# A change to a kernel

A Trainium2 kernel in Tile for eight cores. Each change is traced through the code before it is run; then its result is given, and at the end why.

## The inputs

From the reference program:

~~~python
kernel_name = 'mk_conv_attn_hybrid_d2_conv_nchw512_r4_6087c5'
~~~

The reference program's inputs, by name, type and shape, before any split over the cores:

~~~text
x: bfloat16 [32, 128, 32, 32]
L0_conv_gn_w: bfloat16 [128]
L0_conv_gn_b: bfloat16 [128]
L0_conv_qkv_w: bfloat16 [384, 128]
L0_conv_qkv_b: bfloat16 [384]
L0_conv_proj_w: bfloat16 [128, 128]
L0_conv_proj_b: bfloat16 [128]
L1_attn_in_proj_w: bfloat16 [384, 128]
L1_attn_in_proj_b: bfloat16 [384]
L1_attn_out_w: bfloat16 [128, 128]
L1_attn_out_b: bfloat16 [128]
L1_attn_ln1_g: bfloat16 [128]
L1_attn_ln1_b: bfloat16 [128]
L1_attn_w1: bfloat16 [512, 128]
L1_attn_b1: bfloat16 [512]
L1_attn_w2: bfloat16 [128, 512]
L1_attn_b2: bfloat16 [128]
L1_attn_ln2_g: bfloat16 [128]
L1_attn_ln2_b: bfloat16 [128]
L1_ffn_kernel: bfloat16 [128, 128]
L1_ffn_bias: bfloat16 [128]
L1_ffn_input_scale: bfloat16 [1]
L1_ffn_kernel_scale: bfloat16 [1]
L1_ffn_output_grad_scale: bfloat16 [1]
~~~

## The kernel

This version passes the check below.

~~~python
import numpy as np
import ml_dtypes
from concourse import mybir
import concourse.bass as bass
from concourse.libnrt import ArmIdentity, get_dma_mask_from_physical
F32 = mybir.dt.float32
BF = mybir.dt.bfloat16
U16 = mybir.dt.uint16
A = mybir.AluOpType
AF = mybir.ActivationFunctionType
ET = mybir.EngineType
AX = mybir.AxisListType
NB = 4
CH = 512
def input_shard_spec():
    return {"x": (("core_a", "core_b", "hbm"), None, None, None)}
GAP = 2
LIVE = 8
PACE = 3
def _const_arrays():
    bf = ml_dtypes.bfloat16
    ident = np.eye(128, dtype=np.float32)
    cen = ident - 1.0 / 128
    sel = np.zeros((128, 2, 32), np.float32)
    for s in range(2):
        sel[:, s, 16 * s:16 * s + 16] = 1.0 / 128
    sc = np.zeros((128, 8), np.float32)
    for g in range(8):
        sc[16 * g, g] = 1.0
    cb = np.concatenate([ident, cen, sel.reshape(128, 64), sc], axis=1).astype(bf)
    grp = np.kron(np.eye(32), np.full((4, 4), 0.25)).astype(np.float32)
    c = np.arange(128)
    me = (((c >> 4) & 1) == 0).astype(np.float32)
    cf = np.concatenate([grp, me[:, None], 1 - me[:, None]], axis=1).astype(np.float32)
    return cb, cf
class Model:
    def __init__(self):
        self.e = {"pe": 0.0, "act": 0.0, "dve": 0.0, "pool": 0.0}
        self.t = 0.0
        self.out = 0.0
        self.slots = {"G": [0.0] * 4, "S": [0.0] * 2}
        self.used = []
        self.lat = 0
    def begin(self, t):
        self.t = self.out = t
        self.used = []
    def slot(self, kind):
        q = self.slots[kind]
        f = q.pop(0)
        f = f if f < 1e11 else self.e["pe"] + 900
        q.append(1e12)
        self.e["pe"] = max(self.e["pe"], f)
        self.used.append((kind, q, len(q) - 1))
    def pe(self, cost):
        self.e["pe"] = max(self.e["pe"], self.t) + cost
    def op(self, eng, cost, after="pe"):
        t0 = max(self.t, self.e["pe"] + 170) if after == "pe" else self.out
        self.e[eng] = max(self.e[eng], t0) + cost
        self.out = max(self.out, self.e[eng] + 60)
    def fin(self, eng, cost):
        return max(self.e[eng], max(self.t, self.e["pe"] + 170)) + cost
    def end(self):
        self.out = max(self.out, self.e["pe"])
        for k, q in self.slots.items():
            for i, v in enumerate(q):
                if v == 1e12:
                    q[i] = self.out
        return self.out
def kernel(tc, ins, outs):
    nc = tc.nc
    out = outs[0]
    PS = bass.MemoryType.PSUM
    arms = {ArmIdentity(k, n=128).logical: ArmIdentity(k, n=128) for k in range(128)}
    cb_np, cf_np = _const_arrays()
    cb_d = nc.inline_tensor(cb_np, name="cst_bf")
    cf_d = nc.inline_tensor(cf_np, name="cst_f")
    M = Model()
    from contextlib import ExitStack
    with ExitStack() as es:
        P = lambda name, bufs, **k: es.enter_context(tc.tile_pool(name=name, bufs=bufs, **k))
        wp = P("wp", 1)
        big = P("big", 3)
        wk = P("wk", 2)
        sm = P("sm", 4)
        psS = P("psS", 2, space=PS)
        psG = P("psG", 4, space=PS)
        V, S, T, GP = nc.vector, nc.scalar, nc.tensor, nc.gpsimd
        def G(shape=(128, 512), dt=F32):
            M.slot("G")
            return psG.tile(list(shape), dt, tag="G", name="g")
        def GS():
            M.slot("S")
            return psS.tile([128, 2, 512], F32, tag="S", name="s")
        def mm(o, l, r, start=True, stop=True):
            n = 1
            for d in r.shape[1:]:
                n *= d
            M.pe(max(25, n * 0.515))
            T.matmul(o, l, r, start=start, stop=stop)
        def tr(o, i):
            M.pe(66)
            T.transpose(o, i, ident)
        def evac(o, p, bias=None, relu=False):
            n = 1
            for d in o.shape[1:]:
                n *= d
            ca, cd = 50 + .83 * n + (94 if bias is not None else 0), 64 + 1.04 * n + (60 if bias is not None else 0)
            if M.fin("act", ca) <= M.fin("dve", cd):
                M.op("act", ca)
                if bias is None:
                    S.copy(o, p)
                else:
                    S.activation(o, p, AF.Relu if relu else AF.Identity, bias=bias)
            else:
                M.op("dve", cd)
                if bias is None:
                    V.tensor_copy(o, p)
                elif relu:
                    V.tensor_scalar(o, p, bias, 0.0, A.add, A.max)
                else:
                    V.tensor_scalar(o, p, bias, None, A.add)
        def tt(o, a, b, op, pool_bias=0):
            fp = max(M.e["pool"], M.out) + 1110
            fd = max(M.e["dve"], M.out) + 360 + pool_bias
            if fp < fd:
                M.op("pool", 1110, "out")
                GP.tensor_tensor(o, a, b, op)
            else:
                M.op("dve", 360, "out")
                V.tensor_tensor(o, a, b, op)
        def evac_sq(z, zsq, p, bias):
            lat = M.lat
            n = 512
            d0 = M.fin("dve", 660)
            a0 = M.fin("act", 571)
            aa = M.fin("act", 1142)
            ab = max(a0, d0)
            if ab + (500 - lat) < min(max(M.e["pool"], min(a0, d0) + 60) + 1110, max(M.e["dve"], min(a0, d0) + 60) + 360 + 500 - lat):
                M.op("dve", 660)
                V.tensor_scalar(z, p, bias, None, A.add)
                M.op("act", 571)
                S.activation(zsq, p, AF.Square, bias=bias)
            else:
                evac(z, p, bias)
                tt(zsq, z, z, A.mult, 500 - lat)
        S.preload_act_table_set("natural_log_exp_and_others")
        xs = [wp.tile([128, 1024], BF, name=f"xs{b}") for b in range(NB)]
        cb = wp.tile([128, 328], BF, name="cb")
        cf = wp.tile([128, 130], F32, name="cf")
        wqkv = wp.tile([128, 3, 128], BF, name="wqkv")
        rows0 = wp.tile([32, 128], BF, name="rows0")
        rows1 = wp.tile([32, 128], BF, name="rows1")
        V.memset(rows0[:], 0.0)
        V.memset(rows1[:], 0.0)
        wpr = wp.tile([128, 128], BF, name="wpr")
        xv = [ins["x"][b].rearrange("c h w -> c (h w)") for b in range(NB)]
        nc.sync.dma_start(out=xs[0][:, 0:512], in_=xv[0][:, 0:512])
        nc.scalar.dma_start(out=xs[0][:, 512:1024], in_=xv[0][:, 512:1024])
        nc.sync.dma_start(out=wqkv[:], in_=ins["L0_conv_qkv_w"].rearrange("(t o) c -> o t c", t=3))
        nc.scalar.dma_start(out=cf[:], in_=cf_d[:])
        ri = {}
        def load_rows(tile, src, engs):
            r0 = 0
            for i, (nm, n) in enumerate(src):
                ri[nm] = r0
                engs[i % len(engs)].dma_start(out=tile[r0:r0 + n, :], in_=ins[nm].rearrange("(t c) -> t c", t=n))
                r0 += n
        load_rows(rows0, [("L0_conv_gn_w", 1), ("L0_conv_gn_b", 1), ("L0_conv_qkv_b", 3), ("L0_conv_proj_b", 1)], [nc.gpsimd])
        nc.sync.dma_start(out=cb[:], in_=cb_d[:])
        nc.scalar.dma_start(out=wpr[:], in_=ins["L0_conv_proj_w"][:, :])
        win = wp.tile([128, 3, 128], BF, name="win")
        wo = wp.tile([128, 128], BF, name="wo")
        w1 = wp.tile([128, 4, 128], BF, name="w1")
        w2 = wp.tile([128, 512], BF, name="w2")
        wf = wp.tile([128, 128], BF, name="wf")
        scb = wp.tile([128, 2], BF, name="scb")
        nc.sync.dma_start(out=win[:], in_=ins["L1_attn_in_proj_w"].rearrange("(t o) c -> o t c", t=3))
        load_rows(rows1, [("L1_attn_in_proj_b", 3), ("L1_attn_out_b", 1), ("L1_attn_ln1_g", 1), ("L1_attn_ln1_b", 1),
                          ("L1_attn_b1", 4), ("L1_attn_b2", 1), ("L1_attn_ln2_g", 1), ("L1_attn_ln2_b", 1), ("L1_ffn_bias", 1)],
                  [nc.gpsimd, nc.sync])
        nc.sync.dma_start(out=wo[:], in_=ins["L1_attn_out_w"][:, :])
        nc.sync.dma_start(out=xs[1][:], in_=xv[1])
        nc.sync.dma_start(out=w1[:], in_=ins["L1_attn_w1"].rearrange("(t o) c -> o t c", t=4))
        nc.sync.dma_start(out=w2[:], in_=ins["L1_attn_w2"][:, :])
        nc.gpsimd.dma_start(out=wf[:], in_=ins["L1_ffn_kernel"][:, :])
        nc.gpsimd.dma_start(out=scb[:, 0:1], in_=ins["L1_ffn_input_scale"].rearrange("(a b) -> a b", a=1).to_broadcast([128, 1]))
        nc.gpsimd.dma_start(out=scb[:, 1:2], in_=ins["L1_ffn_kernel_scale"].rearrange("(a b) -> a b", a=1).to_broadcast([128, 1]))
        for b in range(2, NB):
            nc.sync.dma_start(out=xs[b][:], in_=xv[b])
        ident = cb[:, 0:128]
        cen = cb[:, 128:256]
        grp = cf[:, 0:128]
        me, mo = cf[:, 128:129], cf[:, 129:130]
        def sel(s):
            return cb[:, 256 + 32 * s:288 + 32 * s]
        epsc = wp.tile([128, 1], F32, name="epsc")
        V.memset(epsc[:], 1e-5)
        sel8 = wp.tile([128, 8, 128], BF, name="sel8")
        rcall = wp.tile([128, 2 * NB, 36], F32, name="rcall")
        cols = {}
        def columns(rows, key):
            pc = G((128, 32), BF)
            T.transpose(pc[:], rows[:], cb[0:32, 0:32])
            colb = wp.tile([128, 32], BF, name="colb" + key)
            colf = wp.tile([128, 32], F32, name="colf" + key)
            V.tensor_copy(colf[:], pc[:])
            V.tensor_copy(colb[:], pc[:])
            cols[key] = (colb, colf)
        def ck(nm):
            return "0" if nm.startswith("L0") else "1"
        def cB(nm, k=0, n=1):
            return cols[ck(nm)][0][:, ri[nm] + k:ri[nm] + k + n]
        def cF(nm, k=0, n=1):
            return cols[ck(nm)][1][:, ri[nm] + k:ri[nm] + k + n]
        scale0 = 128.0 ** -0.5
        W = {}
        gnst = [None] * NB
        def gnstats(b):
            st = sm.tile([128, 12], F32, tag="st", name="st")
            V.bn_stats(st[:, 0:6], xs[b][:, 0:512])
            V.bn_stats(st[:, 6:12], xs[b][:, 512:1024])
            mv = sm.tile([128, 2], F32, tag="mv", name="mv")
            V.bn_aggr(mv[:], st[:])
            V.scalar_tensor_tensor(mv[:, 1:2], mv[:, 0:1], mv[:, 0:1], mv[:, 1:2], A.mult, A.add)
            M.op("dve", 1450, "out")
            gnst[b] = mv
        def l0weights():
            pg = G((128, 128))
            mm(pg[:], wqkv[:, 0, :], wqkv[:, 1, :])
            g0f = wp.tile([128, 128], F32, name="g0f")
            g0b = wp.tile([128, 128], BF, name="g0b")
            S.copy(g0f[:], pg[:])
            S.copy(g0b[:], pg[:])
            columns(rows0, "0")
            pt = G((128, 128), BF)
            tr(pt[:], wpr[:])
            wprT = wp.tile([128, 128], BF, name="wprT")
            V.tensor_copy(wprT[:], pt[:])
            pr = G((128, 128))
            mm(pr[:], wqkv[:, 2, :], wprT[:])
            r0f = wp.tile([128, 128], F32, name="r0f")
            r0b = wp.tile([128, 128], BF, name="r0b")
            S.copy(r0f[:], pr[:])
            S.copy(r0b[:], pr[:])
            pk = G((128, 2))
            mm(pk[:, 0:1], wqkv[:, 1, :], cB("L0_conv_qkv_b", 0))
            mm(pk[:, 1:2], wprT[:], cB("L0_conv_qkv_b", 2))
            bqk = wp.tile([128, 1], F32, name="bqk")
            c0 = wp.tile([128, 1], F32, name="c0")
            V.tensor_copy(bqk[:], pk[:, 0:1])
            V.tensor_scalar(c0[:], pk[:, 1:2], cF("L0_conv_proj_b"), None, A.add)
            W.update(g0f=g0f, g0b=g0b, r0f=r0f, r0b=r0b, bqk=bqk, c0=c0)
        gnc = [None] * NB
        gpr = [None] * NB
        vts = [None] * NB
        pts = {}
        def gn(b):
            mv = gnst[b]
            pm = G((128, 2))
            mm(pm[:], grp, mv[:])
            gm = sm.tile([128, 2], F32, tag="gm", name="gm")
            V.tensor_copy(gm[:], pm[:])
            ng = sm.tile([128, 1], F32, tag="ng", name="ng")
            V.scalar_tensor_tensor(ng[:], gm[:, 0:1], gm[:, 0:1], gm[:, 1:2], A.mult, A.subtract)
            M.op("dve", 200)
            rl = sm.tile([128, 1], F32, tag="rl", name="rl")
            S.activation(rl[:], ng[:], AF.Ln, bias=epsc[:], scale=-1.0)
            S.activation(rl[:], rl[:], AF.Exp, scale=-0.5)
            M.op("act", 340, "out")
            L = sm.tile([128, 128], BF, tag="L", name="L")
            V.tensor_scalar(L[:], W["g0f"][:], rl[:], cF("L0_conv_gn_w"), A.mult, A.mult)
            a = sm.tile([128, 1], F32, tag="a", name="a")
            V.tensor_scalar(a[:], rl[:], cF("L0_conv_gn_w"), None, A.mult)
            R = sm.tile([128, 128], BF, tag="R", name="R")
            V.tensor_scalar(R[:], W["r0f"][:], a[:], None, A.mult)
            bb = sm.tile([128, 1], F32, tag="bb", name="bb")
            V.tensor_scalar(bb[:], gm[:, 0:1], a[:], -1.0, A.mult, A.mult)
            bbb = sm.tile([128, 1], BF, tag="bbb", name="bbb")
            V.tensor_scalar(bbb[:], bb[:], cF("L0_conv_gn_b"), None, A.add)
            asc = sm.tile([128, 1], F32, tag="asc", name="asc")
            V.tensor_scalar(asc[:], a[:], scale0, None, A.mult)
            M.op("dve", 800, "out")
            yield
            g = big.tile([128, 1024], BF, tag="gp", name="gp")
            ps = [G(), G()]
            pb = G((128, 2))
            mm(ps[0][:], L[:], xs[b][:, 0:512])
            mm(pb[:, 0:1], W["g0b"][:], bbb[:])
            mm(pb[:, 1:2], W["r0b"][:], bbb[:])
            mm(ps[1][:], L[:], xs[b][:, 512:1024])
            be = sm.tile([128, 1], F32, tag="be", name="be")
            V.tensor_scalar(be[:], pb[:, 0:1], W["bqk"][:], asc[:], A.add, A.mult)
            M.op("dve", 150)
            V.tensor_scalar(g[:, 0:512], ps[0][:], asc[:], be[:], A.mult, A.add)
            M.op("dve", 660)
            S.activation(g[:, 512:1024], ps[1][:], AF.Identity, bias=be[:], scale=asc[:])
            M.op("act", 660)
            c1 = sm.tile([128, 1], F32, tag="c1", name="c1")
            V.tensor_scalar(c1[:], pb[:, 1:2], W["c0"][:], None, A.add)
            M.op("dve", 130)
            gnc[b] = c1
            gpr[b] = g
            yield
            vt = big.tile([128, 8, 129], BF, tag="vt", name="vt")
            GP.memset(vt[:, :, 128:129], 1.0)
            for h in range(2):
                p = G()
                for j in range(4):
                    m = h * 4 + j
                    mm(p[:, j * 128:(j + 1) * 128], xs[b][:, m * 128:(m + 1) * 128], R[:])
                evac(vt[:, h * 4:(h + 1) * 4, 0:128], p[:].rearrange("p (j c) -> p j c", j=4))
                if h == 0:
                    yield
            vts[b] = vt
        def score0(b, c):
            PT = big.tile([128, 8, 512], BF, tag="PT", name="PT", bufs=3)
            pts[b, c] = PT
            for m in range(0, 8, 2):
                p = GS()
                for h in range(2):
                    mm(p[:, h, :], xs[b][:, (m + h) * 128:(m + h + 1) * 128], gpr[b][:, c * 512:(c + 1) * 512])
                S.activation(PT[:, m:m + 2, :], p[:], AF.Exp)
                M.op("act", 904)
                yield "S" if m < 6 else "G"
        def prep():
            GP.tensor_copy(sel8[:], cb[:, 320:328].unsqueeze(2).to_broadcast([128, 8, 128]))
            M.op("pool", 1000, "out")
            columns(rows1, "1")
            pw = G((128, 384), BF)
            for t in range(3):
                tr(pw[:, t * 128:(t + 1) * 128], win[:, t, :])
            winT = wp.tile([128, 384], BF, name="winT")
            evac(winT[:], pw[:])
            yield
            pw = G((128, 384))
            mm(pw[:], cen, winT[:])
            wq = wp.tile([128, 128], BF, name="wq")
            V.tensor_scalar(wq[:], pw[:, 0:128], 0.25, None, A.mult)
            wkv = wp.tile([128, 256], BF, name="wkv")
            evac(wkv[:], pw[:, 128:384])
            bq = wp.tile([128, 1], F32, name="bq")
            V.tensor_scalar(bq[:], cF("L1_attn_in_proj_b", 0), 0.25, None, A.mult)
            M.op("dve", 300, "out")
            yield
            pw = G((128, 512), BF)
            for t in range(4):
                tr(pw[:, t * 128:(t + 1) * 128], w1[:, t, :])
            w1T = wp.tile([128, 512], BF, name="w1T")
            evac(w1T[:], pw[:])
            pw = G((128, 128))
            mm(pw[:], wo[:], cen)
            cwo = wp.tile([128, 128], BF, name="cwo")
            evac(cwo[:], pw[:])
            yield
            w1g = wp.tile([128, 512], BF, name="w1g")
            V.tensor_scalar(w1g[:], w1T[:], cF("L1_attn_ln1_g"), None, A.mult)
            pw = G((128, 4))
            for t in range(4):
                mm(pw[:, t:t + 1], w1T[:, t * 128:(t + 1) * 128], cB("L1_attn_ln1_b"))
            b1e = wp.tile([128, 4], F32, name="b1e")
            V.tensor_tensor(b1e[:], pw[:], cF("L1_attn_b1", 0, 4), A.add)
            tmp = sm.tile([128, 1], BF, tag="tmpb", name="tmpb")
            V.tensor_scalar(tmp[:], cF("L1_attn_b2"), cF("L1_attn_ln1_b"), None, A.add)
            pw = G((128, 4))
            mm(pw[:, 0:1], cen, cB("L1_attn_out_b"), True, False)
            mm(pw[:, 0:1], cwo[:], cB("L1_attn_in_proj_b", 2), False, True)
            mm(pw[:, 1:2], cen, tmp[:])
            mm(pw[:, 2:3], cen, cB("L1_attn_ln2_b"))
            cz = wp.tile([128, 3], F32, name="cz")
            V.tensor_copy(cz[:], pw[:, 0:3])
            M.op("dve", 600)
            yield
            pw = G()
            for t in range(4):
                mm(pw[:, t * 128:(t + 1) * 128], w2[:, t * 128:(t + 1) * 128], cen)
            cw2 = wp.tile([128, 512], BF, name="cw2")
            evac(cw2[:], pw[:])
            cg1 = wp.tile([128, 128], BF, name="cg1")
            V.tensor_scalar(cg1[:], cen, cF("L1_attn_ln1_g"), None, A.mult)
            bfin = wp.tile([128, 1], F32, name="bfin")
            V.tensor_scalar(bfin[:], cF("L1_ffn_bias"), cF("L1_attn_ln2_b"), None, A.add)
            M.op("dve", 300)
            yield
            sc = wp.tile([128, 2], F32, name="sc")
            V.tensor_copy(sc[:], scb[:])
            s2 = wp.tile([128, 2], F32, name="s2")
            V.tensor_tensor(s2[:, 0:1], sc[:, 0:1], sc[:, 0:1], A.mult)
            V.tensor_scalar(s2[:, 1:2], s2[:, 0:1], 1e-5, None, A.mult)
            sin = wp.tile([128, 1], F32, name="sin")
            V.scalar_tensor_tensor(sin[:], sc[:, 0:1], -1.0, sc[:, 0:1], A.mult, A.max)
            isk = wp.tile([128, 1], F32, name="isk")
            V.reciprocal(isk[:], sc[:, 1:2])
            ky = wp.tile([128, 128], BF, name="ky")
            V.tensor_scalar(ky[:], wf[:], isk[:], None, A.mult)
            kq = wp.tile([128, 128], BF, name="kq")
            quant(kq[:], ky[:], [128, 128])
            kqs = wp.tile([128, 128], BF, name="kqs")
            V.tensor_scalar(kqs[:], kq[:], sin[:], sc[:, 1:2], A.mult, A.mult)
            M.op("dve", 1000, "out")
            W.update(wq=wq, wk=wkv[:, 0:128], wv=wkv[:, 128:256], bq=bq, cwo=cwo, cz=cz, w1g=w1g, b1e=b1e,
                     cw2=cw2, cg1=cg1, g2=cF("L1_attn_ln2_g"), bfin=bfin, s2=s2, kq=kqs)
        def quant(o, y, shape):
            E = wk.tile(shape, BF, tag="qE" + str(shape[1]), name="qE")
            V.tensor_scalar(E[:].bitcast(U16), y.bitcast(U16), 0x7F80, None, A.bitwise_and)
            V.tensor_scalar(E[:], E[:], 2.0 ** -6, 24.0, A.max, A.mult)
            M.op("dve", 410, "out")
            w_ = wk.tile(shape, BF, tag="qw" + str(shape[1]), name="qw")
            tt(w_[:], y, E[:], A.add, 300 - M.lat)
            tt(w_[:], w_[:], E[:], A.subtract, 300 - M.lat)
            V.tensor_scalar(o, w_[:], 448.0, -448.0, A.min, A.max)
            M.op("dve", 205, "out")
        def ln_apply(o, z, zsq, eps=None, scl=1.0, g=None):
            pv = G((128, 64))
            for s in range(2):
                for j in range(4):
                    c = j * 128 + s * 64
                    M.pe(10)
                    T.matmul(pv[32 * j:32 * j + 32, :], sel(s), zsq[:, c:c + 64], start=s == 0, stop=s == 1)
            rs = sm.tile([128, 64], F32, tag="rs", name="rs")
            S.activation(rs[:], pv[:], AF.Ln, bias=epsc[:] if eps is None else eps, scale=scl)
            M.op("act", 200)
            rb = sm.tile([128, 64], BF, tag="rb", name="rb")
            S.activation(rb[:], rs[:], AF.Exp, scale=-0.5)
            M.op("act", 105, "out")
            yield
            pbc = G()
            for q in range(8):
                mm(pbc[:, q * 64:(q + 1) * 64], sel8[:, q, :], rb[:])
            if g is None:
                V.tensor_tensor(o, pbc[:], z, A.mult)
            else:
                V.scalar_tensor_tensor(o, pbc[:], g, z, A.mult, A.mult)
            M.op("dve", 605)
            yield
        def av0(b, c, On, rc0):
            for h in range(2):
                p = G((128, 2, 129))
                for jj in range(2):
                    n = h * 2 + jj
                    for m in range(8):
                        mm(p[:, jj, :], pts[b, c][:, m, n * 128:(n + 1) * 128], vts[b][:, m, :], m == 0, m == 7)
                rc = rc0[:, h * 2:h * 2 + 2].unsqueeze(2)
                V.reciprocal(rc, p[:, :, 128:129])
                V.tensor_tensor(On[:, h * 2:h * 2 + 2, :], p[:, :, 0:128], rc.to_broadcast([128, 2, 128]), A.mult)
                M.op("dve", 420)
                yield
        osb = [wp.tile([128, 1024], BF, name=f"osb{b}") for b in range(NB)]
        v1s = [wp.tile([128, 4, 8, 17], BF, name=f"v1_{i}") for i in range(4)]
        for v1 in v1s:
            GP.memset(v1[:, :, :, 16:17], 1.0)
        def stageC(b, c):
            tk = slice(c * CH, (c + 1) * CH)
            c1 = gnc[b]
            rc0 = rcall[:, b * 2 + c, :]
            yield from score0(b, c)
            On = wk.tile([128, 4, 128], BF, tag="On", name="On")
            yield from av0(b, c, On, rc0)
            t = wk.tile([128, CH], BF, tag="t", name="t", bufs=LIVE)
            p = G()
            on_pe = M.e["dve"] - M.e["act"] > 500
            if on_pe:
                mm(p[:], ident, xs[b][:, tk], True, False)
            for j in range(4):
                mm(p[:, j * 128:(j + 1) * 128], On[:, j, :], ident, j == 0 and not on_pe, j == 3)
            if on_pe:
                S.activation(t[:], p[:], AF.Identity, bias=c1[:])
                M.op("act", 571)
            else:
                V.scalar_tensor_tensor(t[:], p[:], c1[:], xs[b][:, tk], A.add, A.add)
                M.op("dve", 660)
            yield
            p = G()
            mm(p[:], cen, t[:])
            zsq = wk.tile([128, CH], BF, tag="zsq1", name="zsq")
            S.activation(zsq[:], p[:], AF.Square)
            M.op("act", 478)
            u = wk.tile([128, CH], BF, tag="u", name="u", bufs=4)
            yield
            yield from ln_apply(u[:], t[:], zsq)
            q = wk.tile([128, CH], BF, tag="q", name="q")
            p = G()
            mm(p[:], W["wq"][:], u[:])
            evac(q[:], p[:], W["bq"][:])
            k = wk.tile([128, CH], BF, tag="k", name="k")
            p = G()
            mm(p[:], W["wk"], u[:])
            evac(k[:], p[:])
            q2 = wk.tile([128, 2, CH], BF, tag="q2", name="q2")
            V.tensor_scalar(q2[:, 0, :], q[:], me, None, A.mult)
            V.tensor_scalar(q2[:, 1, :], q[:], mo, None, A.mult)
            M.op("dve", 460, "out")
            yield
            v1 = v1s[(b * 2 + c) % 4]
            p = G()
            for j in range(4):
                mm(p[:, j * 128:(j + 1) * 128], u[:, j * 128:(j + 1) * 128], W["wv"])
            evac(v1[:, :, :, 0:16], p[:].rearrange("p (b h d) -> p b h d", b=4, h=8))
            yield "S"
            pe = wk.tile([128, 4, 256], BF, tag="pe", name="pe")
            for rp in range(2):
                p = GS()
                for bl in range(4):
                    for w in range(4):
                        for rr in range(2):
                            r = rp * 2 + rr
                            t0 = bl * 128 + w * 32
                            M.pe(8)
                            T.matmul(p[32 * w:32 * w + 32, rr, bl * 64:bl * 64 + 64].rearrange("p (j q) -> p j q", j=2),
                                     k[32 * r:32 * r + 32, t0:t0 + 32], q2[32 * r:32 * r + 32, :, t0:t0 + 32],
                                     start=True, stop=True)
                S.activation(pe[:, rp * 2:rp * 2 + 2, :], p[:, :, 0:256], AF.Exp)
                M.op("act", 480)
                yield "S"
            at = wk.tile([128, 4, 128], BF, tag="at", name="at")
            for wpi in range(2):
                p = GS()
                for h in range(8):
                    for bl in range(4):
                        for ww in range(2):
                            w = wpi * 2 + ww
                            q0 = bl * 64 + (h % 2) * 32
                            M.pe(5)
                            T.matmul(p[32 * bl:32 * bl + 32, ww, h * 17:h * 17 + 17],
                                     pe[32 * w:32 * w + 32, h // 2, q0:q0 + 32],
                                     v1[32 * w:32 * w + 32, bl, h, :], start=True, stop=True)
                pv = p[:, :, 0:136].rearrange("p w (h d) -> p w h d", h=8)
                rc = rc0[:, 4 + 16 * wpi:20 + 16 * wpi].rearrange("p (w h) -> p w h", w=2).unsqueeze(3)
                V.reciprocal(rc, pv[:, :, :, 16:17])
                V.tensor_tensor(at[:, wpi * 2:wpi * 2 + 2, :].rearrange("p w (h d) -> p w h d", h=8),
                                pv[:, :, :, 0:16], rc.to_broadcast([128, 2, 8, 16]), A.mult)
                M.op("dve", 505)
                yield "S" if wpi == 0 else "G"
            p = G((128, 4, 128), BF)
            for w in range(4):
                tr(p[:, w, :], at[:, w, :])
            aT = wk.tile([128, CH], BF, tag="aT", name="aT")
            V.tensor_copy(aT[:].rearrange("p (b w q) -> p w b q", b=4, w=4), p[:].rearrange("p w (b q) -> p w b q", b=4))
            M.op("dve", 335)
            yield
            p = G()
            mm(p[:], cen, u[:], True, False)
            mm(p[:], W["cwo"][:], aT[:], False, True)
            z = wk.tile([128, CH], BF, tag="z2", name="z")
            zsq = wk.tile([128, CH], BF, tag="zsq2", name="zsq")
            evac_sq(z[:], zsq[:], p[:], W["cz"][:, 0:1])
            xh = wk.tile([128, CH], BF, tag="xh", name="xh", bufs=3)
            yield
            yield from ln_apply(xh[:], z[:], zsq)
            hh = wk.tile([128, 4, CH], BF, tag="hh", name="hh")
            for f in range(4):
                p = G()
                mm(p[:], W["w1g"][:, f * 128:(f + 1) * 128], xh[:])
                evac(hh[:, f, :], p[:], W["b1e"][:, f:f + 1], True)
                if f % 2:
                    yield
            p = G()
            mm(p[:], W["cg1"][:], xh[:], True, False)
            for f in range(4):
                mm(p[:], W["cw2"][:, f * 128:(f + 1) * 128], hh[:, f, :], False, f == 3)
            z = wk.tile([128, CH], BF, tag="z3", name="z")
            zsq = wk.tile([128, CH], BF, tag="zsq3", name="zsq")
            evac_sq(z[:], zsq[:], p[:], W["cz"][:, 1:2])
            y2 = wk.tile([128, CH], BF, tag="y2", name="y2")
            yield
            yield from ln_apply(y2[:], z[:], zsq, g=W["g2"])
            t2 = wk.tile([128, CH], BF, tag="t2", name="t2", bufs=3)
            M.begin(M.t)
            tt(t2[:], y2[:], t[:], A.add, 500 - M.lat)
            yield
            p = G()
            mm(p[:], cen, t2[:])
            z = wk.tile([128, CH], BF, tag="z4", name="z")
            zsq = wk.tile([128, CH], BF, tag="zsq4", name="zsq")
            evac_sq(z[:], zsq[:], p[:], W["cz"][:, 2:3])
            y = wk.tile([128, CH], BF, tag="y", name="y")
            yield
            yield from ln_apply(y[:], z[:], zsq, eps=W["s2"][:, 1:2], scl=W["s2"][:, 0:1])
            yq = wk.tile([128, CH], BF, tag="yq", name="yq")
            M.begin(M.t)
            quant(yq[:], y[:], [128, CH])
            yield
            p = G()
            mm(p[:], W["kq"][:], yq[:])
            V.scalar_tensor_tensor(osb[b][:, tk], p[:], W["bfin"][:], t2[:], A.add, A.add)
            M.op("dve", 660)
        recv = [nc.dram_tensor(f"recv{b}", [7, 128, 1024], BF) for b in range(NB - 1)]
        recv_s = wp.tile([128, 7, 1024], BF, name="recv_s")
        def rv(b, q, lo, hi):
            return recv[b][q - 1, :, lo:hi] if b < NB - 1 else recv_s[:, q - 1, lo:hi]
        pieces = [(b, 0, 1024) for b in range(NB - 1)] + [(NB - 1, 0, 512), (NB - 1, 512, 1024)]
        with tc.collective(replica_groups=[list(range(8))], shared_outs=[r[:] for r in recv] + [recv_s[:]], sems=len(pieces)) as cc:
            def send(i):
                b, lo, hi = pieces[i]
                for arm in tc.SwitchCoreId([ET.Pool, ET.SP], n=128):
                    r = arm.logical % 8
                    if r:
                        dst = arms[arm.logical - r]
                        cc.remote_dma(rv(b, r, lo, hi), osb[b][:, lo:hi], remote_sem=cc.sems[i], pid=dst.pa.pnc,
                                      routing_id=arm.pa.rid, dma_engine_mask=get_dma_mask_from_physical(arm.pa.phys, dst.pa.phys))
                    else:
                        if i == 0:
                            cc.wait_entry_barrier(synchronizes=[])
                        n = sum(bin(get_dma_mask_from_physical(arms[arm.logical + q].pa.phys, arm.pa.phys)).count("1") for q in range(1, 8))
                        ov = lambda q: out[4 * q + b].rearrange("c h w -> c (h w)")[:, lo:hi]
                        nc.sync.dma_start(out=ov(0), in_=osb[b][:, lo:hi])
                        cc.wait_inc(cc.sems[i], n, acquire=[recv[b][:]] if b < NB - 1 else [recv_s[:, :, lo:hi]])
                        for q in range(1, 8):
                            nc.sync.dma_start(out=ov(q), in_=rv(b, q, lo, hi))
            class Job:
                def __init__(self, kind, b, c, gen, kind0="G"):
                    self.kind, self.b, self.c, self.gen = kind, b, c, gen
                    self.ready, self.idx, self.need = 0.0, 0, kind0
            sent = 0
            fin = set()
            def step(j):
                nonlocal sent
                M.begin(j.ready)
                try:
                    j.need = next(j.gen) or "G"
                    j.idx += 1
                    j.ready = M.end()
                    return True
                except StopIteration:
                    M.end()
                    j.idx = 10 ** 6
                    if j.kind == "C":
                        fin.add((j.b, j.c))
                        while sent < len(pieces):
                            b, lo, hi = pieces[sent]
                            if all((b, x) in fin for x in range(lo // 512, hi // 512)):
                                send(sent)
                                sent += 1
                            else:
                                break
                    return False
            M.begin(0.0)
            gnstats(0)
            l0weights()
            M.end()
            g0 = Job("N", 0, 0, gn(0))
            while step(g0):
                pass
            cj = [Job("C", b, c, stageC(b, c), "S") for b in range(NB) for c in range(2)]
            for j in cj:
                j.ready = M.e["pe"]
            pj = Job("P", 0, 0, prep())
            pj.ready = M.e["pe"]
            gj = {b: Job("N", b, 0, gn(b)) for b in range(1, NB)}
            nxt_stats = 1
            gdone = {0}
            pdone = False
            while any(j.idx < 10 ** 6 for j in cj):
                cand = []
                nlive = sum(0 < j.idx < 10 ** 6 for j in cj)
                for i, j in enumerate(cj):
                    if j.idx >= 10 ** 6:
                        continue
                    if j.b not in gdone:
                        continue
                    if j.idx == 0 and (nlive >= LIVE or (i >= 3 and cj[i - 3].idx < 6)):
                        continue
                    if i and cj[i - 1].idx < j.idx + GAP:
                        continue
                    if j.idx >= 8 and not pdone:
                        continue
                    cand.append((i * PACE + j.idx, j))
                for b, j in gj.items():
                    if j.idx < 10 ** 6 and b - 1 in gdone and cj[2 * b - 2].idx >= 1:
                        cand.append((2 * b * PACE - 3 + j.idx, j))
                if not pdone and cj[0].idx >= 1:
                    cand.append((2 + j.idx, pj))
                def start(j):
                    return max(j.ready, M.e["pe"], M.slots[j.need][0])
                s0 = min(start(j) for _, j in cand)
                pri, j = min((x for x in cand if start(x[1]) <= s0 + 150), key=lambda x: x[0])
                if j.kind == "N" and j.idx == 0:
                    M.begin(M.e["pe"])
                    gnstats(j.b)
                    j.ready = M.out
                M.lat = 0 if cj[-1].idx < 9 else 500
                alive = step(j)
                if not alive and j.kind == "N":
                    gdone.add(j.b)
                if not alive and j.kind == "P":
                    pdone = True
~~~

## The check

Each version is built for the chip and then run in the instruction-level simulator with its race detector on. The run must end, and the outputs must be finite and agree with the reference within bounds. A version can fail by a data race, a semaphore race, a deadlock, NaN or inf, wrong values, a read of memory that it has not written, or a refusal by the build. The simulator fills memory that was never written with NaN and refuses most reads of bytes that still belong to an earlier tile. Tile gives a tile its slot at its first write; tiles of one tag take their slots in the order in which the code first writes them, while other ready work may be reordered; a deadlock over slots is found when the kernel is built.

## Change 1, to the kernel above

~~~diff
--- before.py
+++ after.py
@@ -1,3 +1,4 @@
+import copy
 import numpy as np
 import ml_dtypes
 from concourse import mybir
@@ -6,6 +7,7 @@
 F32 = mybir.dt.float32
 BF = mybir.dt.bfloat16
 U16 = mybir.dt.uint16
+I32 = mybir.dt.int32
 A = mybir.AluOpType
 AF = mybir.ActivationFunctionType
 ET = mybir.EngineType
@@ -17,6 +19,9 @@
 GAP = 2
 LIVE = 8
 PACE = 3
+GUARD_LAST = True
+RC_MAX = 1e25
+RC_MIN = 1e-25
 def _const_arrays():
     bf = ml_dtypes.bfloat16
     ident = np.eye(128, dtype=np.float32)
@@ -79,9 +84,21 @@
     with ExitStack() as es:
         P = lambda name, bufs, **k: es.enter_context(tc.tile_pool(name=name, bufs=bufs, **k))
         wp = P("wp", 1)
-        big = P("big", 3)
-        wk = P("wk", 2)
-        sm = P("sm", 4)
+        bigp = P("big", 3)
+        sl = P("sl", 1)
+        class Sel:
+            def __init__(self, pool):
+                self.pool = pool
+            def tile(self, shape, dt, tag, name, **k):
+                if not safe[0]:
+                    return self.pool.tile(shape, dt, tag=tag, name=name, **k)
+                tag = {"zsq1": "zsq", "zsq2": "zsq", "zsq3": "zsq", "zsq4": "zsq", "z2": "z", "z3": "z", "z4": "z",
+                       "aT": "zsq", "y": "q", "qE512": "zsq"}.get(tag, tag)
+                return sl.tile(shape, dt, tag="s" + tag, name="s" + name)
+        safe = [False]
+        big = Sel(bigp)
+        wk = Sel(P("wk", 2))
+        sm = Sel(P("sm", 4))
         psS = P("psS", 2, space=PS)
         psG = P("psG", 4, space=PS)
         V, S, T, GP = nc.vector, nc.scalar, nc.tensor, nc.gpsimd
@@ -122,7 +139,7 @@
         def tt(o, a, b, op, pool_bias=0):
             fp = max(M.e["pool"], M.out) + 1110
             fd = max(M.e["dve"], M.out) + 360 + pool_bias
-            if fp < fd:
+            if fp < fd and not safe[0]:
                 M.op("pool", 1110, "out")
                 GP.tensor_tensor(o, a, b, op)
             else:
@@ -135,7 +152,7 @@
             a0 = M.fin("act", 571)
             aa = M.fin("act", 1142)
             ab = max(a0, d0)
-            if ab + (500 - lat) < min(max(M.e["pool"], min(a0, d0) + 60) + 1110, max(M.e["dve"], min(a0, d0) + 60) + 360 + 500 - lat):
+            if safe[0] or ab + (500 - lat) < min(max(M.e["pool"], min(a0, d0) + 60) + 1110, max(M.e["dve"], min(a0, d0) + 60) + 360 + 500 - lat):
                 M.op("dve", 660)
                 V.tensor_scalar(z, p, bias, None, A.add)
                 M.op("act", 571)
@@ -193,6 +210,8 @@
         me, mo = cf[:, 128:129], cf[:, 129:130]
         def sel(s):
             return cb[:, 256 + 32 * s:288 + 32 * s]
+        ones = wp.tile([128, 1], BF, name="ones")
+        V.memset(ones[:], 1.0)
         epsc = wp.tile([128, 1], F32, name="epsc")
         V.memset(epsc[:], 1e-5)
         sel8 = wp.tile([128, 8, 128], BF, name="sel8")
@@ -302,7 +321,7 @@
             gpr[b] = g
             yield
             vt = big.tile([128, 8, 129], BF, tag="vt", name="vt")
-            GP.memset(vt[:, :, 128:129], 1.0)
+            (V if safe[0] else GP).memset(vt[:, :, 128:129], 1.0)
             for h in range(2):
                 p = G()
                 for j in range(4):
@@ -315,6 +334,22 @@
         def score0(b, c):
             PT = big.tile([128, 8, 512], BF, tag="PT", name="PT", bufs=3)
             pts[b, c] = PT
+            if safe[0]:
+                for n in range(4):
+                    n0 = c * 512 + n * 128
+                    p = GS()
+                    for h in range(2):
+                        mm(p[:, h, :], gpr[b][:, n0:n0 + 128], xs[b][:, h * 512:(h + 1) * 512])
+                    mx = sm.tile([128, 1], F32, tag="mx0", name="mx0")
+                    V.tensor_reduce(mx[:], p[:], op=A.max, axis=AX.XY)
+                    V.tensor_scalar(mx[:], mx[:], -1.0, None, A.mult)
+                    Pn = wk.tile([128, 1024], BF, tag="Pn", name="Pn")
+                    S.activation(Pn[:].rearrange("p (h m) -> p h m", h=2), p[:], AF.Exp, bias=mx[:])
+                    p = G((128, 8, 128), BF)
+                    for m in range(8):
+                        tr(p[:, m, :], Pn[:, m * 128:(m + 1) * 128])
+                    V.tensor_copy(PT[:, :, n * 128:(n + 1) * 128], p[:])
+                return
             for m in range(0, 8, 2):
                 p = GS()
                 for h in range(2):
@@ -490,14 +525,38 @@
             V.tensor_scalar(q2[:, 1, :], q[:], mo, None, A.mult)
             M.op("dve", 460, "out")
             yield
-            v1 = v1s[(b * 2 + c) % 4]
+            if safe[0]:
+                v1 = wk.tile([128, 4, 8, 17], BF, tag="v1", name="v1")
+                V.memset(v1[:, :, :, 16:17], 1.0)
+            else:
+                v1 = v1s[(b * 2 + c) % 4]
             p = G()
             for j in range(4):
                 mm(p[:, j * 128:(j + 1) * 128], u[:, j * 128:(j + 1) * 128], W["wv"])
             evac(v1[:, :, :, 0:16], p[:].rearrange("p (b h d) -> p b h d", b=4, h=8))
             yield "S"
             pe = wk.tile([128, 4, 256], BF, tag="pe", name="pe")
-            for rp in range(2):
+            if safe[0]:
+                for rp in range(2):
+                    p = GS()
+                    for bl in range(4):
+                        for w in range(4):
+                            for rr in range(2):
+                                r = rp * 2 + rr
+                                t0 = bl * 128 + w * 32
+                                for j in range(2):
+                                    c0_ = bl * 64 + j * 32
+                                    T.matmul(p[32 * w:32 * w + 32, rr, c0_:c0_ + 32], q2[32 * r:32 * r + 32, j, t0:t0 + 32],
+                                             k[32 * r:32 * r + 32, t0:t0 + 32], start=True, stop=True)
+                    sv = p[:, :, 0:256].rearrange("p r (g k) -> p r g k", g=8)
+                    mx = sm.tile([128, 2, 8, 1], F32, tag="mx1", name="mx1")
+                    V.tensor_reduce(mx[:, :, :, 0], sv, op=A.max, axis=AX.X)
+                    d = wk.tile([128, 2, 8, 32], F32, tag="sd", name="sd")
+                    V.tensor_tensor(d[:], sv, mx[:].to_broadcast([128, 2, 8, 32]), A.subtract)
+                    eb = wk.tile([128, 2, 256], BF, tag="eb", name="eb")
+                    S.activation(eb[:], d[:].rearrange("p r g k -> p r (g k)"), AF.Exp)
+                    V.transpose(pe[:, rp * 2:rp * 2 + 2, :], eb[:])
+            for rp in range(0 if safe[0] else 2):
                 p = GS()
                 for bl in range(4):
                     for w in range(4):
@@ -606,6 +665,37 @@
                         cc.wait_inc(cc.sems[i], n, acquire=[recv[b][:]] if b < NB - 1 else [recv_s[:, :, lo:hi]])
                         for q in range(1, 8):
                             nc.sync.dma_start(out=ov(q), in_=rv(b, q, lo, hi))
+            flags = {}
+            def flag(b):
+                r = rcall[:, 2 * b:2 * b + 2, :]
+                f = sm.tile([128, 2], F32, tag="fl", name="fl")
+                V.tensor_reduce(f[:, 0:1], r, op=A.max, axis=AX.XY)
+                V.tensor_reduce(f[:, 1:2], r, op=A.min, axis=AX.XY)
+                V.tensor_scalar(f[:, 0:1], f[:, 0:1], RC_MAX, None, A.is_gt)
+                V.tensor_scalar(f[:, 1:2], f[:, 1:2], RC_MIN, None, A.is_lt)
+                fb = sm.tile([128, 1], BF, tag="fb", name="fb")
+                V.tensor_tensor(fb[:], f[:, 0:1], f[:, 1:2], A.max)
+                M.op("dve", 700, "out")
+                p = G((1, 1))
+                mm(p[:], fb[:], ones[:])
+                fi = wp.tile([1, 1], I32, name=f"fi{b}")
+                V.tensor_copy(fi[:], p[:])
+                M.op("dve", 70)
+                flags[b] = fi
+            def guard(b):
+                keep = (copy.deepcopy(M.__dict__), gnst[b], gnc[b], gpr[b], vts[b])
+                bad = nc.values_load(flags[b][0:1, 0:1], engines=[ET.PE, ET.Activation, ET.DVE], min_val=0, max_val=128)
+                with tc.If(bad > 0):
+                    safe[0] = True
+                    gnstats(b)
+                    for _ in gn(b):
+                        pass
+                    for c in range(2):
+                        for _ in stageC(b, c):
+                            pass
+                    safe[0] = False
+                M.__dict__.update(keep[0])
+                gnst[b], gnc[b], gpr[b], vts[b] = keep[1:]
             class Job:
                 def __init__(self, kind, b, c, gen, kind0="G"):
                     self.kind, self.b, self.c, self.gen = kind, b, c, gen
@@ -627,7 +717,9 @@
                         fin.add((j.b, j.c))
                         while sent < len(pieces):
                             b, lo, hi = pieces[sent]
-                            if all((b, x) in fin for x in range(lo // 512, hi // 512)):
+                            if all((b, x) in fin for x in range(2 if GUARD_LAST else hi // 512)):
+                                if lo == 0:
+                                    guard(b)
                                 send(sent)
                                 sent += 1
                             else:
@@ -679,6 +771,10 @@
                     j.ready = M.out
                 M.lat = 0 if cj[-1].idx < 9 else 500
                 alive = step(j)
+                if j.kind == "C" and j.b not in flags and all(cj[2 * j.b + x].idx >= 16 for x in range(2)):
+                    M.begin(j.ready)
+                    flag(j.b)
+                    M.end()
                 if not alive and j.kind == "N":
                     gdone.add(j.b)
                 if not alive and j.kind == "P":
~~~

### Trace

1. The diff in order.
   - New names `copy`, `I32`, `GUARD_LAST`, `RC_MAX`, `RC_MIN`.
   - Pool `sl` (bufs 1), and a `Sel` wrapper round `big`, `wk`, `sm` that merges tags while `safe[0]` holds.
   - `tt`, `evac_sq` and the `vt` memset leave Pool when safe.
   - Tile `ones`.
   - A max-subtracting `score0`.
   - A private `v1`, and a second `pe` path with a VectorE transpose.
   - `flag(b)` reduces `rcall` to `fi{b}`.
   - `guard(b)` reloads it into registers and wraps a recomputation in `tc.If`.
   - The send condition waits for both halves, and `flag` is called at idx 16.

2. Space is near the limit, so bytes per partition, padded to 32.
   - `wp`: `xs` 8192, `osb` 8192, `recv_s` 14336, `v1s` 4352, `sel8` 2048, `rcall` 1152, and the weights, columns, `ones` and four `fi`: 52960 in all.
   - `big`: 3 x (2048 + 2080 + 8192) = 36960.
   - `wk`: `t` 8192, `u` 4096, `xh` and `t2` 3072 each, seventeen 1 KiB tags twice = 34816, `q2`, `pe`, `hh` 16384, the 128-wide quant pair 1024: 70656.
   - `sm`: 1376 x 4 = 5504.
   - `sl`: `gp`, `vt`, `PT`, `Pn` 14368; thirteen 1 KiB tags 13312; `q2`, `v1`, `pe`, `sd`, `eb`, `hh` 12352; small tiles 1376: 41408.
   - Total 207488. The Trainium skill's SBUF page gives about 208 KiB usable on trn2, so about 5,300 bytes remain. PSUM tags are unchanged: 2 x 2 + 4 x 1 = 8 banks.

3. Is every `rcall` byte written before `flag` reads it? Yields of `stageC`: score0 1 to 4, av0 5 and 6, `t` 7, `zsq` 8, ln_apply 9 and 10, `q2` 11, `v1` 12, `pe` 13 and 14, `at` 15 and 16. `rc0` columns 0:4 are written by idx 6, 4:20 by 15, 20:36 by 16. The test `idx >= 16 for x in range(2)` therefore sees all 2 x 36 columns written in program order. A finished job has idx 10**6, which also passes. The second half crosses 16 before it ends, so `flags[b]` exists when `guard(b)` runs.

4. Operands of `flag`. Two XY reduces give `f[:, 0:1]` and `f[:, 1:2]`; `is_gt` and `is_lt` make 0 or 1; `fb` is bf16 with exact 0/1. The matmul has stationary [128,1], moving [128,1], output [1,1], all from partition 0. VectorE copies it to int32, a value up to 128, inside `max_val=128`. `values_load` reads `fi`, written just before. For ordinary inputs the reciprocal sums lie far inside 1e-25 to 1e25, so the flag is 0 and the block is skipped at run time; it must still build.

5. Does an engine outside `[ET.PE, ET.Activation, ET.DVE]` get work inside the block? `gnstats` is VectorE; `gn` uses VectorE, ScalarE and PE, its Pool memset becoming `(V if safe[0] else GP)`. `tt` has `fp < fd and not safe[0]`. The `v1` ones go through `V.memset`. `evac` picks ScalarE or VectorE. `quant` calls only `V` and `tt`. No DMA occurs in `gn` or `stageC`. Nothing is left on Pool or SP.

6. Can one-slot tags in `sl` lock?
   - `szsq`: `zsq1` is read by its ln_apply before `aT` is written; `aT` is read by the `cwo` matmul, whose PSUM result `zsq2` comes from; `zsq3`, `zsq4` follow the same way; `qE512` is written after `y`, which needs `zsq4` consumed.
   - `sz`: `z2` is last read when `xh` is formed, `z3` at `y2`, `z4` at `y`. `sq`: `q` is read by `q2` before `y`.
   - `st`: statistics tile tag `st` becomes `sst`, while `t` becomes `st`, so no collision arises.
   - For c = 1, `PT` needs c = 0's av0 finished, and `t` needs c = 0's `t2`; both precede in code. `gp`, `vt`, `c1` serve both halves from one write.
   - PSUM: no generator holds a `G` or `GS` tile over a yield, so the block starts with all earlier tiles having their last readers before it.

7. Safe `score0`. Query block n: stationary `gpr[:, n0:n0+128]`, moving half of `xs`, each half one 512-column bank. Row maximum over both banks, negated, used as Exp bias. Eight transposes of `Pn` fill [128,8,128] bf16, 2048 bytes, one bank; n = 0, n = 3 write `PT` columns 0:128 and 384:512. Layout key-by-query matches av0's reads. The bare `return` in a generator is proper.

8. Safe `pe`. Within one `GS` tile, row tile r = 2rp + rr writes bank rr only, so different row tiles never share a bank of that tile, the hazard that the PSUM page of the Trainium skill names. Output partition is 32w + query, free (rr, bl, j, key). `d` has one PSUM tensor and one SBUF tensor, legal on VectorE. `eb` and `pe` slice are both [128,2,256] bf16; transposing 32x32 blocks gives 32w + key by (rr, bl, j, query), the earlier `pe` layout. 256 divides by 32, so blocks never straddle rr. Whether the builder takes the 3-D operand of `V.transpose` is not shown; both are contiguous over 512 columns.

9. Python state. `keep` deep-copies the model, and `M.__dict__.update` restores it with `gnst`, `gnc`, `gpr`, `vts`. `pts[b, c]` stays replaced, but both halves are finished. Every call to `Sel.tile` passes `tag` and `name`; `bufs` is passed on when not safe and dropped in `sl`.

10. Sends. With `range(2)` piece (3,0,512) waits for both halves; `lo == 0` calls `guard` once per image, before `send`. Writes of `osb` inside the block come before the remote reads in code, and Tile tracks both. The counts in `wait_inc` and the pieces are untouched, so all cores still match.

11. Weighing. No step ended in a fault. The riskiest new accesses are the conditional rewrite of `osb` ahead of the sends, closed by `guard(b)` preceding `send(sent)`, and the space margin of about 5,300 bytes, closed by the sum in step 2. Residual doubt is on the builder's acceptance of the 3-D transpose. The forecast is that the version passes.

Verdict before the run: it passes the check (chance of passing: 73 in 100).

### Result

The version passed the check.

## Why change 1 passed

A near version deadlocked:

~~~text
concourse.bass_interp.DeadlockException: Deadlock detected!
Tile s_3960 (needed by I-3961, InstMatmult from kernel.py::116) is waiting for a slot of tag 'S' of pool 'psS' (bufs=2); all of that tag's slots are held by s_3924, s_3942.
Tile smx0_3945 (needed by I-3946, InstTensorReduce from kernel.py::344) is waiting for a slot of tag 'smx0' (without tag= or offset=, a tile's tag is its name) of pool 'sl' (bufs=1); all of that tag's slots are held by smx0_3927.
Tile sPn_3930 (needed by I-3931, InstActivation from kernel.py::347) is waiting for a slot of tag 'sPn' (without tag= or offset=, a tile's tag is its name) of pool 'sl' (bufs=1); all of that tag's slots are held by sPn_3912.
[cut]
~~~

From that version to this one:

~~~diff
--- before.py
+++ after.py
@@ -94,5 +94,5 @@
                     return self.pool.tile(shape, dt, tag=tag, name=name, **k)
                 tag = {"zsq1": "zsq", "zsq2": "zsq", "zsq3": "zsq", "zsq4": "zsq", "z2": "z", "z3": "z", "z4": "z",
-                       "At": "z", "q": "z", "aT": "zsq", "y": "z", "qE512": "zsq"}.get(tag, tag)
+                       "aT": "zsq", "y": "q", "qE512": "zsq"}.get(tag, tag)
                 return sl.tile(shape, dt, tag="s" + tag, name="s" + name)
         safe = [False]
~~~

The merged one-slot tags of `sl` were the likeliest place to break. `ln_apply(y[:], z[:], zsq, ...)` ends in one instruction, `V.tensor_tensor(o, pbc[:], z, A.mult)`, that writes `y` and is the last reader of `z4`. In the near version `"y": "z"` puts both under tag `sz`. `y` needs the slot at that write, yet `z4` frees it only when that same instruction has read it, so neither can happen. The rule, stated under the check: a tile takes its slot at its first write.

In this version `"y": "q"` gives `y` the slot of `q`, whose last readers are the two `q2` writes, far earlier. The other merges also hold: `aT` follows the readers of `zsq1`, and `qE512` follows `y`.

The message names a pile-up and is cut before any line on `sz`. Likely link: the `kq` matmul's `G` tile follows `y` in code, so the `G` tiles of the next half's `score0` wait behind it. Then `sPn_3930`, `smx0_3945` and `s_3960` wait on `sPn_3912`, `smx0_3927`, `s_3924` and `s_3942`, as successive `n` trips would. The near map's `"At"` matches no tag, and its `"q": "z"` closes no cycle, since `q` is read before `z2` is written.

On a chip. No chip run of this version is shown, and a pass in the simulator leaves that open.

The trace in hindsight. The forecast was right. Step 6 decided it: "`z4` at `y`" for tag `sz` and "`q` is read by `q2` before `y`" for `sq` are the facts that separate this version from the deadlocked one, though the step did not say that `y` must not share with `z4`. One detail is false, in step 4: `fi` is not "written just before" the load. `flag(b)` writes it once both halves have reached idx 16, and `guard(b)` loads it only after both have finished; the write still comes first in code, so the conclusion of the step holds. The recount of step 2 gives 52960 + 36960 + 70656 + 5504 + 41408 = 207488, leaving about 5,300 bytes of about 208 KiB. Step 11 named the `osb` rewrite and the space as riskiest and left out the slot merging. The pass settles the doubt of step 8 on the 3-D operand of `V.transpose`: the build takes it. Whether the guarded block computes right values when `bad > 0` is not shown by this run if the flag stayed 0.

To carry over. When tile tags are merged into a one-slot pool, check each instruction that writes one tile while being the last reader of another: those two tiles must not share a tag.
